# A change to a kernel

A Trainium2 kernel in raw Bass for eight cores. Each change is traced through the code before it is run; then its result is given, and at the end why.

## The inputs

The reference program's inputs, by name, type and shape, before any split over the cores:

~~~text
L0_attn_hidden_states: float32 [4, 2048, 2048]
L0_attn_w_q: float32 [128, 2048]
L0_attn_w_k: float32 [128, 2048]
L0_attn_w_v: float32 [128, 2048]
L0_attn_w_o: float32 [2048, 128]
L0_attn_gate: float32 [1]
L0_attn_M: float32 [128, 128]
L0_attn_z: float32 [128]
L0_ffn_w_gate: float32 [8192, 2048]
L0_ffn_w_up: float32 [8192, 2048]
L0_ffn_w_down: float32 [2048, 8192]
~~~

## The kernel

This version passes the check below. Parts that the changes do not touch are left out, as marked.

~~~python
import numpy as np
import concourse.bass as bass
import concourse.mybir as mybir
from concourse.bass_utils import run_bass_kernel_spmd
from contextlib import ExitStack
F32 = mybir.dt.float32
BF16 = mybir.dt.bfloat16
F16 = mybir.dt.float16
F8 = mybir.dt.float8e4
U16 = mybir.dt.uint16
Alu = mybir.AluOpType
Act = mybir.ActivationFunctionType
Axis = mybir.AxisListType
B, S, H, D, I = 4, 2048, 2048, 128, 8192
T = 1024
HT = T // 2
NC = H // 128
NG = I // 2048
EPS_ATT = 1e-6
EPS_LN = 1e-5
W_UNIT = 2.0 ** -14
A_UNIT = 2.0 ** -6
W_MAX = 6.0 * W_UNIT
A_MAX = 7.5 * A_UNIT
ROUND_512 = 1.5 * 2.0 ** 32
STICKY = 2.0 ** 110
TINY = 2.0 ** -100
SILU_SCALE = 2.0 ** 16
Y_SCALE = 2.0 ** 32
EXP_BITS = 0x7F80
ALL_BITS = 0x7FFF
KV_ORDER = (0, 1, 4, 5, 2, 3, 6, 7)
def units():
    order = [("gu", 0, t) for t in range(NC)]
    for g in range(NG):
        if g + 1 < NG:
            order += [("gu", g + 1, t) for t in range(NC)]
        order += [("dn", g, j) for j in range(NC // 2)]
    return order
UNITS = units()
NU = len(UNITS)
def gu_index(v):
    if 0 <= v < NU and UNITS[v][0] == "gu":
        return UNITS[v][1] * NC + UNITS[v][2]
    return None
def dn_index(v):
    if 0 <= v < NU and UNITS[v][0] == "dn":
        return (UNITS[v][1] * (NC // 2) + UNITS[v][2]) * 4
    return None
def gu_unit(n):
    return [v for v in range(NU) if gu_index(v) == n][0]
def dn_unit(e):
    return [v for v in range(NU) if dn_index(v) == e - e % 4][0]
LAST = (NG - 1) * NC * 2
DN_ALL = NG * NC * 2
def part_buffer(e):
    return e % 2 if e % (2 * NC) < 4 else e % 4
def part_uses(e, b):
    return sum(1 for k in range(e) if part_buffer(k) == b)
def slots_to_quantize(u):
    if not 0 <= u < NU:
        return []
    kind, g, t = UNITS[u]
    if kind == "gu" and g > 0:
        return [(g - 1) * NC + t]
    if kind == "dn" and g == NG - 2:
        return [(NG - 1) * NC + 2 * t, (NG - 1) * NC + 2 * t + 1]
    return []
def build_program():
    nc = bass.Bass("TRN2", target_bir_lowering=False)
    xown = nc.dram_tensor("xown", [NC, 128, T], F32, kind="ExternalInput").ap()
    xprev = nc.dram_tensor("xprev", [NC, 128, T], F32, kind="ExternalInput").ap()
    wqA = nc.dram_tensor("wqA", [128, H], F32, kind="ExternalInput").ap()
    wkA = nc.dram_tensor("wkA", [128, H], F32, kind="ExternalInput").ap()
    wvA = nc.dram_tensor("wvA", [128, H], F32, kind="ExternalInput").ap()
    woA = nc.dram_tensor("woA", [128, H], F32, kind="ExternalInput").ap()
    Mm = nc.dram_tensor("Mm", [D, D], F32, kind="ExternalInput").ap()
    zv = nc.dram_tensor("zv", [D, 1], F32, kind="ExternalInput").ap()
    gate = nc.dram_tensor("gate", [128, 1], F32, kind="ExternalInput").ap()
    cflag = nc.dram_tensor("cflag", [128, 1], F32, kind="ExternalInput").ap()
    umask = nc.dram_tensor("umask", [128, 128], F32, kind="ExternalInput").ap()
    identf = nc.dram_tensor("identf", [128, 128], F32, kind="ExternalInput").ap()
    swapf = nc.dram_tensor("swapf", [128, 128], F32, kind="ExternalInput").ap()
    onesh = nc.dram_tensor("onesh", [128, 128], F32, kind="ExternalInput").ap()
    wgA = nc.dram_tensor("wgA", [NG, NC, 128, H], F32, kind="ExternalInput").ap()
    wuA = nc.dram_tensor("wuA", [NG, NC, 128, H], F32, kind="ExternalInput").ap()
    wdA = nc.dram_tensor("wdA", [NG, NC, 128, H], F32, kind="ExternalInput").ap()
    yout = nc.dram_tensor("y", [8, 128, H], F32, kind="ExternalOutput").ap()
    resd = nc.dram_tensor("resd", [NC // 2, 128, 8, 2, 128], F32, kind="Internal").ap()
    with ExitStack() as st:
        sem = lambda n: st.enter_context(nc.semaphore(n))
        sb = lambda n, shp, dt=F32: st.enter_context(nc.sbuf_tensor(n, shp, dt))
        XQ = sb("XQ", [128, NC * T], BF16)
        INTER = sb("INTER", [128, NC * T])
        IQ = sb("IQ", [128, NC * T], BF16)
        WST = [sb("WST0", [128, 4096]), sb("WST1", [128, 4096])]
        ABS = sb("ABS", [128, 4096], BF16)
        Y16 = sb("Y16", [128, 4096], F16)
        WQ = [sb("WQ0", [128, 4096], BF16), sb("WQ1", [128, 4096], BF16)]
        YB = sb("YB", [128, 2 * HT])
        IM = sb("IM", [128, 4 * T], BF16)
        IABS, IRUN, IEM, IINV = (IM[:, i * T:(i + 1) * T] for i in range(4))
        Q8 = sb("Q8", [128, T], F8)
        AM = [sb("AM0", [128, 256], BF16), sb("AM1", [128, 256], BF16)]
        AMX = sb("AMX", [128, 256], BF16)
        WEM = sb("WEM", [128, 256], BF16)
        WINV = sb("WINV", [128, 256], BF16)
        swapb = sb("swapb", [128, 128], BF16)
        bank = [st.enter_context(nc.psum_tensor(f"bank{i}", [128, 512], F32)) for i in range(8)]
        psP, psI = bank[6], bank[7]
        kvbank = lambda k: bank[k % 4][:, (k // 4) * 256:(k // 4 + 1) * 256]
        rbank = (bank[3], bank[4], bank[5], bank[7])
        turn_bank = lambda n: (bank[0], bank[3], bank[4], bank[5])[n % 4] if n < NC else psI
        islot = lambda t: INTER[:, t * T:(t + 1) * T]
        ihalf = lambda t, hf: INTER[:, t * T + hf * HT:t * T + (hf + 1) * HT]
        ps = lambda p: bank[p % 6]
# ... lines 117 to 121 left out
        lobf = lambda ap: ap.bitcast(BF16).rearrange("p (n two) -> p n two", two=2)[:, :, 0]
        wtile = lambda v, i: WST[v % 2][:, i * 2048:(i + 1) * 2048]
        pair3 = lambda ap: ap.rearrange("p (i c m) -> p i c m", i=2, m=128)
        part = [YB[:, 0:HT], YB[:, HT:2 * HT], IABS[:].bitcast(F32), IRUN[:].bitcast(F32)]
        ypart = lambda e: part[part_buffer(e)]
        words = lambda a, n: IQ[:, 2 * a:2 * (a + n)].bitcast(F32)
        halfs = lambda a, n: IQ[:, 2 * a:2 * a + n]
        mwords = lambda a, n: IM[:, 2 * a:2 * (a + n)].bitcast(F32)
# ... lines 130 to 159 left out
        yt = INTER[:].rearrange("p (j k m) -> p j k m", k=8, m=256)
# ... lines 161 to 164 left out
        avg = [YB[:, 644 + 16 * b:648 + 16 * b] for b in range(4)]
        fvar = [YB[:, 648 + 16 * b:650 + 16 * b] for b in range(4)]
        fstd = [YB[:, 650 + 16 * b:652 + 16 * b] for b in range(4)]
        off = YB[:, 704:712]
        yres = [words(2048 * k, 2048) for k in range(4)] + [WST[k // 2][:, (k % 2) * 2048:(k % 2 + 1) * 2048] for k in range(4)]
        d_const = sem("d_const")
        d_turn = [sem(f"d_turn{i}") for i in range(6)]
        d_wat = [sem(f"d_wat{i}") for i in range(4)]
        d_x = [sem(f"d_x{c}") for c in range(NC)]
        d_w = [[sem(f"d_w{s}{i}") for i in range(2)] for s in range(2)]
        d_acc = [sem(f"d_acc{i}") for i in range(4)]
        d_rl = [sem(f"d_rl{j}") for j in range(NC // 2)]
        d_out = sem("d_out")
        wat_cast, w_sum, w_mean, cst_bf, neg_set, zero_set, gate_sig, gate_two = (
# ... lines 179 to 201 left out
        iq_y, iq_c, iq_o = sem("iq_y"), sem("iq_c"), sem("iq_o")
        dn_mm, dn_cp, dn_add = sem("dn_mm"), sem("dn_cp"), sem("dn_add")
        t_mm, t_cp = sem("t_mm"), sem("t_cp")
        y_sq, y_tot, y_avg, y_msq, y_var, y_rec, y_std, y_off, y_nrm_s, y_nrm_v = (
            sem("y_sq"), sem("y_tot"), sem("y_avg"), sem("y_msq"), sem("y_var"), sem("y_rec"), sem("y_std"),
            sem("y_off"), sem("y_nrm_s"), sem("y_nrm_v"))
        def multiplied(h, v):
            if gu_index(v) is not None:
                h.wait_ge(gu_mm, 2 * gu_index(v) + 2)
            else:
                h.wait_ge(dn_mm, dn_index(v) + 4)
        def down_read(h, n):
            h.wait_ge(dn_cp, min(n, LAST))
            if n > LAST:
                h.wait_ge(dn_add, 2 * (n - LAST))
        def bank_read(h, p):
            if p >= 0:
                if gu_index(p // 4) is not None:
                    h.wait_ge(i_mul, 2 * gu_index(p // 4) + (p % 4) // 2 + 1)
                else:
                    down_read(h, dn_index(p // 4) + p % 4 + 1)
        with nc.Block() as blk:
            @blk.sync
            def _(h):
                def load(v, i):
                    kind, g, t = UNITS[v]
                    if kind == "gu":
                        src = (wgA, wuA)[i][g, t]
                    else:
                        src = wdA[g, 2 * t + i]
                    if v >= 2:
                        h.wait_ge(w_y, 2 * (v - 2) + i + 1)
                    h.dma_start(out=wtile(v, i), in_=src).then_inc(d_w[v % 2][i], 16)
                def load_xp(c):
                    if c >= 8:
                        h.wait_ge(wat_cast, (c - 8) // 2 + 1)
                    h.dma_start(out=islot(c), in_=xprev[c]).then_inc(d_x[c], 16)
# ... lines 239 to 269 left out
                for n in range(2 * NC):
                    h.wait_ge(t_cp, n + 1)
                    c, hf = n % NC, n // NC
                    h.dma_start(out=resd[c // 2][:, 4 * hf:4 * hf + 4, c % 2, :],
                                in_=turned[n % 6].rearrange("p (k m) -> p k m", m=128)).then_inc(d_turn[n % 6], 16)
                for v in range(5, NU):
                    for i in range(2):
                        load(v, i)
                    if UNITS[v - 4][0] == "dn" and UNITS[v - 4][1] == NG - 2:
                        j = UNITS[v - 4][2]
                        e = (NG - 2) * NC * 2 + 4 * j
                        h.wait_ge(iq_y, (NG - 1) * NC + 2 * j + 2)
                        for k in range(e, e + 4):
                            h.wait_ge(d_acc[part_buffer(k)], 16 * (part_uses(k, part_buffer(k)) + 1))
                        h.dma_start(out=yt[:, j], in_=resd[j].rearrange("p k i m -> p k (i m)")).then_inc(d_rl[j], 16)
                for k in range(8):
                    if k % 2 == 0:
                        h.wait_ge(y_nrm_s, k // 2 + 1)
                    else:
                        h.wait_ge(y_nrm_v, k // 2 + 1)
                    h.dma_start(out=yout[k], in_=yres[k]).then_inc(d_out, 16)
                h.wait_ge(d_out, 16 * 8)
            @blk.tensor
            def _(h):
                def perm_weights(v):
                    h.wait_ge(w_am, v + 1)
                    if v >= 1:
                        h.wait_ge(w_max, v)
                    h.matmul(psP[:, (v % 2) * 256:(v % 2 + 1) * 256], swapb[:], AM[v % 2][:],
                             start=True, stop=True).then_inc(w_perm, 1)
                def perm_x(hf):
                    h.wait_ge(x_run, (hf + 1) * (NC - 1))
                    if hf > 0:
                        h.wait_ge(x_max, hf)
                    h.matmul(psI[:], swapb[:], IRUN[:, hf * HT:(hf + 1) * HT], start=True, stop=True).then_inc(x_perm, 1)
                def perm_inter(g, hf):
                    h.wait_ge(i_run, (g + 1) * (NC - 1))
                    if hf > 0 or g > 0:
                        h.wait_ge(i_max, 2 * g + hf)
                    h.matmul(psI[:], swapb[:], IRUN[:, hf * HT:(hf + 1) * HT], start=True, stop=True).then_inc(i_perm, 1)
                def turn(n):
                    c, hf = n % NC, n // NC
                    tb = turn_bank(n)
                    h.wait_ge(ln_nrm, n + 1)
                    if n >= NC:
                        h.wait_ge(t_cp, n)
                    elif n >= 4:
                        h.wait_ge(t_cp, n - 3)
                    for q in range(4):
                        mm = h.transpose(tb[:, q * 128:(q + 1) * 128], ihalf(c, hf)[:, q * 128:(q + 1) * 128], ident_s)
                    mm.then_inc(t_mm, 1)
                def clear_kv():
                    for k in range(4):
                        h.matmul(bank[k][:], zeros[:, 0:128], zeros, start=True, stop=False)
# ... lines 324 to 421 left out
                for n in range(NC):
                    turn(n)
                perm_x(1)
                h.wait_ge(ln_var, 2)
                h.wait_ge(t_cp, NC)
                h.wait_ge(w_q, 2)
                for c in range(NC):
                    h.wait_ge(xq_o, c + 1)
# ... lines 430 to 433 left out
                                      start=(c == 0), stop=(c == NC - 1))
                        if c == NC - 1:
                            mm.then_inc(gu_mm, 1)
                    turn(NC + c)
                bank_read(h, 1)
                for c in range(NC):
                    xs = XQ[:, c * T + HT:c * T + 2 * HT]
# ... lines 441 to 444 left out
                for v in range(2, NU):
# ... lines 446 to 467 left out
                    else:
# ... lines 469 to 471 left out
                        for b in range(4):
                            e = e0 + b
                            bank_read(h, 4 * v + b - 6)
                            if b == 0:
                                h.wait_ge(iq_o, (g + 1) * NC)
                            for q in range(2):
                                k = 2 * b + q
                                dst = psD(e)[:, q * 256:(q + 1) * 256].rearrange("p (i m) -> p i m", i=2)
                                for c in range(NC):
                                    mm = h.matmul(dst, src[:, c * T + k * 128:c * T + (k + 1) * 128], w3[:, :, c, :],
                                                  start=(c == 0), stop=(c == NC - 1))
                            mm.then_inc(dn_mm, 1)
                            if b == 2 and after_group:
                                perm_inter(UNITS[v - 1][1], 0)
                            if b == 3:
                                if after_group:
                                    perm_inter(UNITS[v - 1][1], 1)
                                if v + 2 < NU:
                                    perm_weights(v + 2)
            @blk.scalar
            def _(h):
                def weight_abs(v, i):
                    h.wait_ge(d_w[v % 2][i], 16 * (v // 2 + 1))
                    if v >= 1:
                        h.wait_ge(w_am, v)
                    h.activation(ABS[:, i * 2048:(i + 1) * 2048], hi_of(wtile(v, i)), Act.Abs).then_inc(w_abs, 1)
                def weight_sticky(v, i):
                    h.activation(lobf(wtile(v, i)), lo16(wtile(v, i)), Act.Copy, scale=STICKY).then_inc(w_stk, 1)
                def silu(n, hf):
                    h.wait_ge(gu_mm, 2 * n + hf + 1)
                    if n >= NC:
                        h.wait_ge(iq_y, n - NC + 1)
                    elif n == 0 and hf == 0:
                        h.wait_ge(xq_y, NC)
                    h.activation(ihalf(n % NC, hf), psG(n, hf)[:], Act.Silu, scale=SILU_SCALE).then_inc(i_silu, 1)
                def inter_abs(n):
                    g, t = n // NC, n % NC
                    h.wait_ge(i_mul, 2 * n + 2)
                    if t == 0:
                        if g == 0:
                            h.wait_ge(x_inv, 2)
                        else:
                            h.wait_ge(i_inv, g)
                        if g >= 2:
                            h.wait_ge(d_acc[3], 16 * part_uses((g - 1) * 2 * NC, 3))
                        dst = IRUN
                    else:
                        if n >= 2:
                            h.wait_ge(i_run, g * (NC - 1) + t - 1)
                        if t == 1 and g >= 2:
                            h.wait_ge(d_acc[2], 16 * part_uses((g - 1) * 2 * NC, 2))
                        dst = IABS
                    h.activation(dst[:], hi_of(islot(t)), Act.Abs).then_inc(i_abs, 1)
                def down_copy(e):
                    h.wait_ge(dn_mm, e + 1)
                    b, g = part_buffer(e), e // (2 * NC)
                    if part_uses(e, b) > 0:
                        h.wait_ge(d_acc[b], 16 * part_uses(e, b))
                    if b == 2:
                        h.wait_ge(i_run, (g + 2) * (NC - 1))
                    if b == 3:
                        h.wait_ge(i_inv, g + 2)
                    h.activation(ypart(e), psD(e)[:], Act.Copy, scale=Y_SCALE).then_inc(dn_cp, 1)
                def y_square(e):
                    j, b = (e - LAST) // 4, (e - LAST) % 4
                    if e == LAST:
                        for i in range(2):
                            h.wait_ge(d_acc[i], 16 * part_uses(LAST, i))
                    for k in (2 * b, 2 * b + 1):
                        h.wait_ge(dn_add, 8 * j + k + 1)
                        if 8 * j + k >= 2:
                            h.wait_ge(y_sq, 8 * j + k - 1)
                        h.activation(junk[k % 2], yt[:, j, k, :], Act.Square, accum_out=ysum(k, 1, j)).then_inc(y_sq, 1)
                def turn_copy(n):
                    h.wait_ge(t_mm, n + 1)
                    if n >= 6:
                        h.wait_ge(d_turn[n % 6], 16 * (n // 6))
                    elif n < 4:
                        h.wait_ge(r_mm, 2 * NC)
                    h.activation(turned[n % 6], turn_bank(n)[:], Act.Copy).then_inc(t_cp, 1)
                def cast_xp(c):
                    h.wait_ge(d_x[c], 16)
                    h.activation(xbf(c), islot(c), Act.Copy).then_inc(xp_cast, 1)
                def square(n):
                    h.wait_ge(r_ev, n + 1)
                    if n >= 4:
                        h.wait_ge(ln_sum, n - 3)
                    h.activation(lsq[n % 4], ihalf(n % NC, n // NC), Act.Square).then_inc(r_sq, 1)
                def root(hf):
                    h.wait_ge(ln_rec, hf + 1)
                    h.activation(rstd[hf], var[hf], Act.Sqrt).then_inc(ln_std, 1)
                def norm_abs(hf, c):
                    n = hf * NC + c
                    h.wait_ge(ln_nrm, n + 1)
                    if c == 0:
                        dst = IRUN[:, hf * HT:(hf + 1) * HT]
                    else:
                        if c >= 3:
                            h.wait_ge(x_run, hf * (NC - 1) + c - 2)
                        elif hf > 0:
                            h.wait_ge(x_run, NC - 1)
                        dst = IABS[:, (c % 2) * HT:(c % 2 + 1) * HT]
                    h.activation(dst, hi_of(ihalf(c, hf)), Act.Abs).then_inc(x_abs, 1)
# ... lines 575 to 623 left out
                h.wait_ge(o_tr, 8)
                h.activation(obf[:, HT:2 * HT], bank[0][:], Act.Copy).then_inc(o_cp, 1)
                for n in range(4):
                    square(n)
# ... lines 628 to 639 left out
                for c in range(NC):
                    norm_abs(1, c)
                    turn_copy(c)
                weight_sticky(3, 0)
                for c in range(NC):
                    turn_copy(NC + c)
                    if c == 7:
                        weight_sticky(3, 1)
                silu(0, 0)
                silu(0, 1)
                inter_abs(0)
                silu(1, 0)
                for v in range(3, NU + 2):
                    w, u = v - 2, v - 1
                    if gu_index(w) is not None:
                        silu(gu_index(w), 1)
                    elif dn_index(w) is not None and w < NU - 1:
                        for e in range(dn_index(w) + 2, dn_index(w) + 4):
                            (down_copy if e < LAST else y_square)(e)
                    if v + 1 < NU:
                        weight_abs(v + 1, 0)
                    if gu_index(w) is not None:
                        inter_abs(gu_index(w))
                    if v + 1 < NU:
                        weight_abs(v + 1, 1)
                    if gu_index(u) is not None:
                        silu(gu_index(u), 0)
                    elif dn_index(u) is not None and u < NU - 1:
                        e = dn_index(u)
                        (down_copy if e < LAST else y_square)(e)
                    if v + 1 < NU:
                        weight_sticky(v + 1, 0)
                    if dn_index(u) is not None and u < NU - 1:
                        e = dn_index(u) + 1
                        (down_copy if e < LAST else y_square)(e)
                    if v + 1 < NU:
                        weight_sticky(v + 1, 1)
                for b in range(4):
                    y_square(DN_ALL - 4 + b)
                    h.wait_ge(y_rec, b + 1)
                    h.activation(fstd[b], fvar[b], Act.Sqrt).then_inc(y_std, 1)
                    h.wait_ge(y_off, b + 1)
                    h.wait_ge(iq_o, NG * NC)
                    h.activation(yres[2 * b].rearrange("p (j m) -> p j m", m=256), yt[:, :, 2 * b, :], Act.Identity,
                                 bias=off[:, b:b + 1], scale=fstd[b][:, 0:1]).then_inc(y_nrm_s, 1)
            @blk.vector
            def _(h):
                def tree1(v):
                    a = pair3(ABS[:])
                    h.wait_ge(w_abs, 2 * v + 2)
                    h.tensor_tensor(a[:, :, 0:8], a[:, :, 0:8], a[:, :, 8:16], Alu.max).then_inc(w_l1, 1)
                def tree2(v):
                    a = pair3(ABS[:])
                    h.wait_ge(w_l1, v + 1)
                    h.tensor_tensor(a[:, :, 0:4], a[:, :, 0:4], a[:, :, 4:8], Alu.max).then_inc(w_l2, 1)
                def tree3(v):
                    a = pair3(ABS[:])
                    h.wait_ge(w_l2, v + 1)
                    h.tensor_tensor(a[:, :, 0:2], a[:, :, 0:2], a[:, :, 2:4], Alu.max).then_inc(w_l3, 1)
                def tree4(v):
                    a = pair3(ABS[:])
                    h.wait_ge(w_l3, v + 1)
                    if v >= 2:
                        h.wait_ge(w_max, v - 1)
                        h.wait_ge(w_perm, v - 1)
                    h.tensor_tensor(AM[v % 2][:].rearrange("p (i m) -> p i m", m=128), a[:, :, 0], a[:, :, 1],
                                    Alu.max).then_inc(w_am, 1)
                def weight_max(v):
                    h.wait_ge(w_perm, v + 1)
                    h.scalar_tensor_tensor(AMX[:], AM[v % 2][:], TINY, psP[:, (v % 2) * 256:(v % 2 + 1) * 256],
                                           Alu.max, Alu.max).then_inc(w_max, 1)
                def weight_pow(v):
                    h.wait_ge(w_max, v + 1)
                    if v > 0:
                        h.wait_ge(w_q, v)
                    h.tensor_scalar(WINV[:].bitcast(U16), AMX[:].bitcast(U16), ALL_BITS, EXP_BITS,
                                    Alu.bitwise_xor, Alu.bitwise_and).then_inc(w_inv, 1)
                    h.tensor_single_scalar(WEM[:].bitcast(U16), AMX[:].bitcast(U16), EXP_BITS,
                                           Alu.bitwise_and).then_inc(w_em, 1)
                def weight_div(v, i):
                    h.wait_ge(w_inv, v + 1)
                    h.wait_ge(w_stk, 2 * v + i + 1)
                    inv = WINV[:, i * 128:(i + 1) * 128].unsqueeze(1).broadcast_to([128, NC, 128])
                    h.scalar_tensor_tensor(Y16[:, i * 2048:(i + 1) * 2048].rearrange("p (c m) -> p c m", m=128),
                                           wtile(v, i).rearrange("p (c m) -> p c m", m=128), W_UNIT * 2.0, inv,
                                           Alu.mult, Alu.mult).then_inc(w_y, 1)
                def weight_round(v):
                    h.wait_ge(w_y, 2 * v + 2)
                    h.tensor_scalar(Y16[:].bitcast(U16), Y16[:].bitcast(U16), ROUND_512, -ROUND_512,
                                    Alu.add, Alu.add).then_inc(w_mag, 1)
                def weight_clip(v):
                    h.wait_ge(w_mag, v + 1)
                    h.tensor_scalar(Y16[:], Y16[:], W_MAX, -W_MAX, Alu.min, Alu.max).then_inc(w_clip, 1)
                def weight_mul(v):
                    h.wait_ge(w_clip, v + 1)
                    h.wait_ge(w_em, v + 1)
                    if v >= 2:
                        multiplied(h, v - 2)
                    em = WEM[:].rearrange("p (i m) -> p i m", m=128).unsqueeze(2).broadcast_to([128, 2, NC, 128])
                    h.tensor_tensor(pair3(WQ[v % 2][:]), pair3(Y16[:]), em, Alu.mult).then_inc(w_q, 1)
                def x_scale(hf):
                    sl = slice(hf * HT, (hf + 1) * HT)
                    h.wait_ge(x_perm, hf + 1)
                    h.scalar_tensor_tensor(IRUN[:, sl], IRUN[:, sl], TINY, psI[:], Alu.max, Alu.max).then_inc(x_max, 1)
                    h.wait_ge(x_max, hf + 1)
                    h.tensor_single_scalar(IEM[:, sl].bitcast(U16), IRUN[:, sl].bitcast(U16), EXP_BITS,
                                           Alu.bitwise_and).then_inc(x_em, 1)
                    h.tensor_scalar(IINV[:, sl].bitcast(U16), IRUN[:, sl].bitcast(U16), ALL_BITS, EXP_BITS,
                                    Alu.bitwise_xor, Alu.bitwise_and).then_inc(x_inv, 1)
                def x_div(c):
                    h.wait_ge(x_inv, 2)
                    if c > 0:
                        h.wait_ge(xq_c, c)
                    h.scalar_tensor_tensor(Q8[:], islot(c), A_UNIT * 2.0, IINV[:], Alu.mult, Alu.mult,
                                           saturate=False).then_inc(xq_y, 1)
                def x_clip(c):
                    h.wait_ge(xq_y, c + 1)
                    h.tensor_scalar(xbf(c), Q8[:], A_MAX, -A_MAX, Alu.min, Alu.max).then_inc(xq_c, 1)
                def x_mul(c):
                    h.wait_ge(xq_c, c + 1)
                    h.wait_ge(x_em, 2)
                    h.tensor_tensor(xbf(c), xbf(c), IEM[:], Alu.mult).then_inc(xq_o, 1)
# ... lines 762 to 776 left out
                def inter_dst(k):
                    return (XQ if k // NC == NG - 1 else IQ)[:, (k % NC) * T:(k % NC + 1) * T]
                def inter_div(k):
                    h.wait_ge(i_inv, k // NC + 1)
                    if k > 0:
                        h.wait_ge(iq_c, k)
                    h.scalar_tensor_tensor(Q8[:], islot(k % NC), A_UNIT * 2.0, IINV[:], Alu.mult, Alu.mult,
                                           saturate=False).then_inc(iq_y, 1)
                def inter_clip(k):
                    g, t = k // NC, k % NC
                    h.wait_ge(iq_y, k + 1)
                    if t == 0 and 1 <= g < NG - 1:
                        h.wait_ge(dn_mm, 2 * NC * g)
                    if t == 0 and g == NG - 1:
                        h.wait_ge(gu_mm, 2 * NC * NG)
                    h.tensor_scalar(inter_dst(k), Q8[:], A_MAX, -A_MAX, Alu.min, Alu.max).then_inc(iq_c, 1)
                def inter_mul(k):
                    h.wait_ge(iq_c, k + 1)
                    h.wait_ge(i_em, k // NC + 1)
                    h.tensor_tensor(inter_dst(k), inter_dst(k), IEM[:], Alu.mult).then_inc(iq_o, 1)
                def mul(n, hf):
                    dst = ihalf(n % NC, hf)
                    h.wait_ge(i_silu, 2 * n + hf + 1)
                    h.tensor_tensor(dst, dst, psU(n, hf)[:], Alu.mult).then_inc(i_mul, 1)
                def run_max(n):
                    g, t = n // NC, n % NC
                    if t == 0:
                        return
                    h.wait_ge(i_abs, n + 1)
                    if t > 1:
                        h.wait_ge(i_run, g * (NC - 1) + t - 1)
                    h.tensor_tensor(IRUN[:], IRUN[:], IABS[:], Alu.max).then_inc(i_run, 1)
                def y_add(e):
                    j, b = (e - LAST) // 4, (e - LAST) % 4
                    h.wait_ge(dn_mm, e + 1)
                    h.wait_ge(d_rl[j], 16)
                    if e == LAST:
                        for i in range(2):
                            h.wait_ge(d_acc[i], 16 * part_uses(LAST, i))
                    for q in range(2):
                        k = 2 * b + q
                        h.scalar_tensor_tensor(yt[:, j, k, :], psD(e)[:, q * 256:(q + 1) * 256], Y_SCALE, yt[:, j, k, :],
                                               Alu.mult, Alu.add, accum_out=ysum(k, 0, j)).then_inc(dn_add, 1)
                def y_statistics(b):
                    h.wait_ge(y_sq, 8 * (NC // 2) - 6 + 2 * b)
                    h.wait_ge(dn_add, 8 * (NC // 2) - 6 + 2 * b)
                    h.tensor_reduce(tot[b], sums[:, 32 * b:32 * (b + 1)].rearrange("p (r j) -> p r j", j=8), Axis.X,
                                    Alu.add).then_inc(y_tot, 1)
                    h.wait_ge(y_tot, b + 1)
                    h.tensor_single_scalar(avg[b], tot[b], 1.0 / H, Alu.mult).then_inc(y_avg, 1)
                    h.wait_ge(y_avg, b + 1)
                    mean, square = avg[b][:, 0:4:2], avg[b][:, 1:4:2]
                    h.tensor_tensor(tot[b][:, 0:2], mean, mean, Alu.mult).then_inc(y_msq, 1)
                    h.wait_ge(y_msq, b + 1)
                    h.scalar_tensor_tensor(fvar[b], square, EPS_LN, tot[b][:, 0:2], Alu.add, Alu.subtract).then_inc(y_var, 1)
                    h.wait_ge(y_var, b + 1)
                    h.reciprocal(fvar[b], fvar[b]).then_inc(y_rec, 1)
                    h.wait_ge(y_std, b + 1)
                    h.scalar_tensor_tensor(off[:, b:b + 1], avg[b][:, 0:1], -1.0, fstd[b][:, 0:1], Alu.mult,
                                           Alu.mult).then_inc(y_off, 1)
                def quantize(v):
                    weight_max(v)
                    weight_pow(v)
                    weight_div(v, 0)
                    weight_div(v, 1)
                    weight_round(v)
                    weight_clip(v)
                def tree(v):
                    tree1(v)
                    tree2(v)
                    tree3(v)
                    tree4(v)
                def kv_sigma(i):
                    k = KV_ORDER[i]
                    h.wait_ge(k_exp, i + 1)
                    h.tensor_single_scalar(pex[i % 2], pex[i % 2], 1.0, Alu.min).then_inc(k_min, 1)
                    h.wait_ge(k_min, i + 1)
                    h.scalar_tensor_tensor(skm[k], kvbank(k)[:, 0:128], 0.0, pex[i % 2], Alu.max, Alu.add).then_inc(k_sig, 1)
                def scan(k):
                    pa, po = bank[4 + k % 2], bank[6 + k % 2]
# ... lines 857 to 881 left out
                def mean_low(hf):
                    h.wait_ge(m_hi, hf + 1)
                    h.tensor_tensor(mlo[hf], bank[1 + hf][:], mhi[hf], Alu.subtract).then_inc(m_lo, 1)
                def variance(hf):
                    h.wait_ge(ln_sum, (hf + 1) * NC)
                    h.tensor_single_scalar(var[hf], bank[1 + hf][:], EPS_LN, Alu.add).then_inc(ln_var, 1)
                    h.wait_ge(ln_var, hf + 1)
                    h.reciprocal(var[hf], var[hf]).then_inc(ln_rec, 1)
                def norm_run(hf, c):
                    n, sl = hf * (NC - 1) + c, slice(hf * HT, (hf + 1) * HT)
                    h.wait_ge(x_abs, hf * NC + c + 1)
                    if c > 1:
                        h.wait_ge(x_run, n - 1)
                    h.tensor_tensor(IRUN[:, sl], IRUN[:, sl], IABS[:, (c % 2) * HT:(c % 2 + 1) * HT],
                                    Alu.max).then_inc(x_run, 1)
# ... lines 897 to 990 left out
                for v in range(3, NU + 2):
                    w, u = v - 2, v - 1
                    slots = slots_to_quantize(u)
                    group_ends = gu_index(w) is not None and gu_index(w) % NC == NC - 1
                    if gu_index(w) is not None:
                        mul(gu_index(w), 1)
                    elif dn_index(w) is not None and w < NU - 1:
                        for e in range(dn_index(w) + 2, dn_index(w) + 4):
                            if e >= LAST:
                                y_add(e)
                    if group_ends:
                        if v < NU:
                            weight_max(v)
# ... lines 1004 to 1033 left out
                    else:
# ... lines 1035 to 1041 left out
                            inter_clip(k)
                        if v < NU:
                            weight_div(v, 0)
                        for k in slots[:1]:
                            inter_mul(k)
                        for k in slots[1:]:
                            inter_div(k)
# ... lines 1049 to 1068 left out
                            weight_mul(v)
                    if gu_index(u) is not None:
                        mul(gu_index(u), 0)
                    elif dn_index(u) is not None and u < NU - 1:
                        for e in range(dn_index(u), dn_index(u) + 2):
                            if e >= LAST:
                                y_add(e)
                for b in range(4):
                    y_add(DN_ALL - 4 + b)
                    y_statistics(b)
                    k = 2 * b + 1
                    h.tensor_scalar(yres[k].rearrange("p (j m) -> p j m", m=256), yt[:, :, k, :], avg[b][:, 2:3],
                                    fstd[b][:, 1:2], Alu.subtract, Alu.mult).then_inc(y_nrm_v, 1)
            @blk.gpsimd
            def _(h):
                for i in range(6):
                    h.wait_ge(d_turn[i], 16 * len(range(i, 2 * NC, 6)))
                for e in range(LAST):
                    j, b = (e // 4) % (NC // 2), e % 4
                    if e >= 2 * NC and j == 0 and b == 0:
                        for i in range(4):
                            h.wait_ge(d_acc[i], 16 * part_uses(e, i))
                    h.wait_ge(dn_cp, e + 1)
                    h.dma_start(out=resd[j][:, 2 * (e % 4):2 * (e % 4) + 2].rearrange("p k i m -> p (k i m)"), in_=ypart(e),
                                accum_op=Alu.add).then_inc(d_acc[part_buffer(e)], 16)
    return nc
_NC_CACHE = [None]
def rows_of_h(a):
    a = a.reshape((64, 2, 16) + a.shape[1:])
    return np.moveaxis(a, (2, 1, 0), (0, 1, 2)).reshape((16, 128) + a.shape[3:])
# ... lines 1099 to 1109 left out
    def up_tiles(w):
        w = f(w).reshape(NG, 64, 2, 16, 64, 2, 16)
        return np.ascontiguousarray(w.transpose(0, 3, 5, 4, 6, 2, 1)).reshape(NG, NC, 128, H)
    def down_tiles(w):
        w = f(w).reshape(64, 2, 16, NG, 64, 2, 16)
        return np.ascontiguousarray(w.transpose(3, 2, 5, 4, 6, 1, 0)).reshape(NG, NC, 128, H)
# ... lines 1116 to 1141 left out
~~~

## The check

Each version is built for the chip and then run in the instruction-level simulator with its race detector on. The run must end, and the outputs must be finite and agree with the reference within bounds. A version can fail by a data race, a semaphore race, a deadlock, NaN or inf, wrong values, a read of memory that it has not written, or a refusal by the build. The simulator fills memory that was never written with NaN and refuses most reads of bytes that still belong to an earlier tile. The race detector takes semaphore waits and drains, with what follows from them, as order. Queue order serves between TensorE's matmuls and transposes, except in the row-tile case below; on another engine it does not order a compute instruction's write after an earlier compute instruction's read, whatever the distance. It also counts as data races, when nothing orders them, two engines on one PSUM bank and 32-partition quadrant, reads included; two matmuls from different row tiles of one tiling mode into one bank and quadrant; and two Pool instructions in which different Q7 cores both read or both write the same 16 partitions, the cores being counted from each operand's start partition. A wait on an engine's compute instruction covers its earlier compute instructions. Most reads of SBUF or PSUM bytes last written under another tensor's name are refused, padding included.

## Change 1, to the kernel above

~~~diff
--- before.py
+++ after.py
@@ -54,9 +54,9 @@
 LAST = (NG - 1) * NC * 2
 DN_ALL = NG * NC * 2
 def part_buffer(e):
-    return e % 2 if e % (2 * NC) < 4 else e % 4
+    return (e // 2) % 2
 def part_uses(e, b):
-    return sum(1 for k in range(e) if part_buffer(k) == b)
+    return sum(1 for k in range(0, e - e % 2, 2) if part_buffer(k) == b)
 def slots_to_quantize(u):
     if not 0 <= u < NU:
         return []
@@ -110,7 +110,7 @@
         psP, psI = bank[6], bank[7]
         kvbank = lambda k: bank[k % 4][:, (k // 4) * 256:(k // 4 + 1) * 256]
         rbank = (bank[3], bank[4], bank[5], bank[7])
-        turn_bank = lambda n: (bank[0], bank[3], bank[4], bank[5])[n % 4] if n < NC else psI
+        turn_bank = lambda n: (bank[0], bank[3], bank[4], bank[5])[n % 4] if n < NC + 8 else psI
         islot = lambda t: INTER[:, t * T:(t + 1) * T]
         ihalf = lambda t, hf: INTER[:, t * T + hf * HT:t * T + (hf + 1) * HT]
         ps = lambda p: bank[p % 6]
@@ -122,8 +122,9 @@
         lobf = lambda ap: ap.bitcast(BF16).rearrange("p (n two) -> p n two", two=2)[:, :, 0]
         wtile = lambda v, i: WST[v % 2][:, i * 2048:(i + 1) * 2048]
         pair3 = lambda ap: ap.rearrange("p (i c m) -> p i c m", i=2, m=128)
-        part = [YB[:, 0:HT], YB[:, HT:2 * HT], IABS[:].bitcast(F32), IRUN[:].bitcast(F32)]
-        ypart = lambda e: part[part_buffer(e)]
+        part = [YB[:], IM[:, 0:2 * T].bitcast(F32)]
+        ypair = lambda e: part[part_buffer(e)]
+        ypart = lambda e: ypair(e)[:, (e % 2) * HT:(e % 2 + 1) * HT]
         words = lambda a, n: IQ[:, 2 * a:2 * (a + n)].bitcast(F32)
         halfs = lambda a, n: IQ[:, 2 * a:2 * a + n]
         mwords = lambda a, n: IM[:, 2 * a:2 * (a + n)].bitcast(F32)
@@ -172,7 +173,7 @@
         d_wat = [sem(f"d_wat{i}") for i in range(4)]
         d_x = [sem(f"d_x{c}") for c in range(NC)]
         d_w = [[sem(f"d_w{s}{i}") for i in range(2)] for s in range(2)]
-        d_acc = [sem(f"d_acc{i}") for i in range(4)]
+        d_acc = [sem(f"d_acc{i}") for i in range(2)]
         d_rl = [sem(f"d_rl{j}") for j in range(NC // 2)]
         d_out = sem("d_out")
         wat_cast, w_sum, w_mean, cst_bf, neg_set, zero_set, gate_sig, gate_two = (
@@ -279,7 +280,7 @@
                         j = UNITS[v - 4][2]
                         e = (NG - 2) * NC * 2 + 4 * j
                         h.wait_ge(iq_y, (NG - 1) * NC + 2 * j + 2)
-                        for k in range(e, e + 4):
+                        for k in (e, e + 2):
                             h.wait_ge(d_acc[part_buffer(k)], 16 * (part_uses(k, part_buffer(k)) + 1))
                         h.dma_start(out=yt[:, j], in_=resd[j].rearrange("p k i m -> p k (i m)")).then_inc(d_rl[j], 16)
                 for k in range(8):
@@ -311,7 +312,7 @@
                     c, hf = n % NC, n // NC
                     tb = turn_bank(n)
                     h.wait_ge(ln_nrm, n + 1)
-                    if n >= NC:
+                    if n >= NC + 8:
                         h.wait_ge(t_cp, n)
                     elif n >= 4:
                         h.wait_ge(t_cp, n - 3)
@@ -422,8 +423,10 @@
                 for n in range(NC):
                     turn(n)
                 perm_x(1)
+                for n in range(NC, NC + 8):
+                    turn(n)
                 h.wait_ge(ln_var, 2)
-                h.wait_ge(t_cp, NC)
+                h.wait_ge(t_cp, NC + 8)
                 h.wait_ge(w_q, 2)
                 for c in range(NC):
                     h.wait_ge(xq_o, c + 1)
@@ -434,7 +437,8 @@
                                       start=(c == 0), stop=(c == NC - 1))
                         if c == NC - 1:
                             mm.then_inc(gu_mm, 1)
-                    turn(NC + c)
+                    if c < 8:
+                        turn(NC + 8 + c)
                 bank_read(h, 1)
                 for c in range(NC):
                     xs = XQ[:, c * T + HT:c * T + 2 * HT]
@@ -480,14 +484,13 @@
                                 for c in range(NC):
                                     mm = h.matmul(dst, src[:, c * T + k * 128:c * T + (k + 1) * 128], w3[:, :, c, :],
                                                   start=(c == 0), stop=(c == NC - 1))
+                                    if b == 2 and after_group and (q, c) == (0, 4):
+                                        perm_inter(UNITS[v - 1][1], 0)
+                                    if b == 2 and after_group and (q, c) == (1, 8):
+                                        perm_inter(UNITS[v - 1][1], 1)
+                                if b == 3 and q == 0 and v + 2 < NU:
+                                    perm_weights(v + 2)
                             mm.then_inc(dn_mm, 1)
-                            if b == 2 and after_group:
-                                perm_inter(UNITS[v - 1][1], 0)
-                            if b == 3:
-                                if after_group:
-                                    perm_inter(UNITS[v - 1][1], 1)
-                                if v + 2 < NU:
-                                    perm_weights(v + 2)
             @blk.scalar
             def _(h):
                 def weight_abs(v, i):
@@ -513,13 +516,13 @@
                         else:
                             h.wait_ge(i_inv, g)
                         if g >= 2:
-                            h.wait_ge(d_acc[3], 16 * part_uses((g - 1) * 2 * NC, 3))
+                            h.wait_ge(d_acc[1], 16 * part_uses((g - 1) * 2 * NC, 1))
                         dst = IRUN
                     else:
                         if n >= 2:
                             h.wait_ge(i_run, g * (NC - 1) + t - 1)
                         if t == 1 and g >= 2:
-                            h.wait_ge(d_acc[2], 16 * part_uses((g - 1) * 2 * NC, 2))
+                            h.wait_ge(d_acc[1], 16 * part_uses((g - 1) * 2 * NC, 1))
                         dst = IABS
                     h.activation(dst[:], hi_of(islot(t)), Act.Abs).then_inc(i_abs, 1)
                 def down_copy(e):
@@ -527,16 +530,14 @@
                     b, g = part_buffer(e), e // (2 * NC)
                     if part_uses(e, b) > 0:
                         h.wait_ge(d_acc[b], 16 * part_uses(e, b))
-                    if b == 2:
+                    if b == 1:
                         h.wait_ge(i_run, (g + 2) * (NC - 1))
-                    if b == 3:
                         h.wait_ge(i_inv, g + 2)
                     h.activation(ypart(e), psD(e)[:], Act.Copy, scale=Y_SCALE).then_inc(dn_cp, 1)
                 def y_square(e):
                     j, b = (e - LAST) // 4, (e - LAST) % 4
                     if e == LAST:
-                        for i in range(2):
-                            h.wait_ge(d_acc[i], 16 * part_uses(LAST, i))
+                        h.wait_ge(d_acc[0], 16 * part_uses(LAST, 0))
                     for k in (2 * b, 2 * b + 1):
                         h.wait_ge(dn_add, 8 * j + k + 1)
                         if 8 * j + k >= 2:
@@ -640,48 +641,58 @@
                 for c in range(NC):
                     norm_abs(1, c)
                     turn_copy(c)
+                for n in range(NC, NC + 8):
+                    turn_copy(n)
                 weight_sticky(3, 0)
-                for c in range(NC):
-                    turn_copy(NC + c)
-                    if c == 7:
-                        weight_sticky(3, 1)
+                for n in range(NC + 8, 2 * NC):
+                    turn_copy(n)
+                weight_sticky(3, 1)
                 silu(0, 0)
                 silu(0, 1)
                 inter_abs(0)
                 silu(1, 0)
                 for v in range(3, NU + 2):
                     w, u = v - 2, v - 1
+                    last = dn_index(w) is not None and dn_index(w) >= LAST
                     if gu_index(w) is not None:
                         silu(gu_index(w), 1)
-                    elif dn_index(w) is not None and w < NU - 1:
-                        for e in range(dn_index(w) + 2, dn_index(w) + 4):
-                            (down_copy if e < LAST else y_square)(e)
+                    elif dn_index(w) is not None and not last:
+                        down_copy(dn_index(w) + 2)
                     if v + 1 < NU:
                         weight_abs(v + 1, 0)
                     if gu_index(w) is not None:
                         inter_abs(gu_index(w))
+                    elif dn_index(w) is not None and not last:
+                        down_copy(dn_index(w) + 3)
                     if v + 1 < NU:
                         weight_abs(v + 1, 1)
                     if gu_index(u) is not None:
                         silu(gu_index(u), 0)
-                    elif dn_index(u) is not None and u < NU - 1:
-                        e = dn_index(u)
-                        (down_copy if e < LAST else y_square)(e)
+                    elif dn_index(u) is not None and dn_index(u) < LAST:
+                        down_copy(dn_index(u))
+                    if last and w < NU - 1:
+                        y_square(dn_index(w))
+                        y_square(dn_index(w) + 1)
                     if v + 1 < NU:
                         weight_sticky(v + 1, 0)
-                    if dn_index(u) is not None and u < NU - 1:
-                        e = dn_index(u) + 1
-                        (down_copy if e < LAST else y_square)(e)
+                    if dn_index(u) is not None and dn_index(u) < LAST:
+                        down_copy(dn_index(u) + 1)
+                    if last and w < NU - 1:
+                        y_square(dn_index(w) + 2)
                     if v + 1 < NU:
                         weight_sticky(v + 1, 1)
+                    if last and w < NU - 1:
+                        y_square(dn_index(w) + 3)
+                h.wait_ge(iq_o, NG * NC)
                 for b in range(4):
                     y_square(DN_ALL - 4 + b)
                     h.wait_ge(y_rec, b + 1)
                     h.activation(fstd[b], fvar[b], Act.Sqrt).then_inc(y_std, 1)
                     h.wait_ge(y_off, b + 1)
-                    h.wait_ge(iq_o, NG * NC)
-                    h.activation(yres[2 * b].rearrange("p (j m) -> p j m", m=256), yt[:, :, 2 * b, :], Act.Identity,
-                                 bias=off[:, b:b + 1], scale=fstd[b][:, 0:1]).then_inc(y_nrm_s, 1)
+                    for i in range(2):
+                        h.activation(yres[2 * b][:, i * T:(i + 1) * T].rearrange("p (j m) -> p j m", m=256),
+                                     yt[:, 4 * i:4 * i + 4, 2 * b, :], Act.Identity,
+                                     bias=off[:, b:b + 1], scale=fstd[b][:, 0:1]).then_inc(y_nrm_s, 1)
             @blk.vector
             def _(h):
                 def tree1(v):
@@ -811,8 +822,7 @@
                     h.wait_ge(dn_mm, e + 1)
                     h.wait_ge(d_rl[j], 16)
                     if e == LAST:
-                        for i in range(2):
-                            h.wait_ge(d_acc[i], 16 * part_uses(LAST, i))
+                        h.wait_ge(d_acc[0], 16 * part_uses(LAST, 0))
                     for q in range(2):
                         k = 2 * b + q
                         h.scalar_tensor_tensor(yt[:, j, k, :], psD(e)[:, q * 256:(q + 1) * 256], Y_SCALE, yt[:, j, k, :],
@@ -994,10 +1004,6 @@
                     group_ends = gu_index(w) is not None and gu_index(w) % NC == NC - 1
                     if gu_index(w) is not None:
                         mul(gu_index(w), 1)
-                    elif dn_index(w) is not None and w < NU - 1:
-                        for e in range(dn_index(w) + 2, dn_index(w) + 4):
-                            if e >= LAST:
-                                y_add(e)
                     if group_ends:
                         if v < NU:
                             weight_max(v)
@@ -1042,6 +1048,8 @@
                             inter_clip(k)
                         if v < NU:
                             weight_div(v, 0)
+                        if dn_index(w) is not None and dn_index(w) >= LAST and w < NU - 1:
+                            y_add(dn_index(w) + 3)
                         for k in slots[:1]:
                             inter_mul(k)
                         for k in slots[1:]:
@@ -1069,10 +1077,9 @@
                             weight_mul(v)
                     if gu_index(u) is not None:
                         mul(gu_index(u), 0)
-                    elif dn_index(u) is not None and u < NU - 1:
-                        for e in range(dn_index(u), dn_index(u) + 2):
-                            if e >= LAST:
-                                y_add(e)
+                    elif dn_index(u) is not None and LAST <= dn_index(u) and u < NU - 1:
+                        for e in range(dn_index(u), dn_index(u) + 3):
+                            y_add(e)
                 for b in range(4):
                     y_add(DN_ALL - 4 + b)
                     y_statistics(b)
@@ -1083,14 +1090,14 @@
             def _(h):
                 for i in range(6):
                     h.wait_ge(d_turn[i], 16 * len(range(i, 2 * NC, 6)))
-                for e in range(LAST):
-                    j, b = (e // 4) % (NC // 2), e % 4
+                for e in range(0, LAST, 2):
+                    j, b = (e // 4) % (NC // 2), (e // 2) % 2
                     if e >= 2 * NC and j == 0 and b == 0:
-                        for i in range(4):
+                        for i in range(2):
                             h.wait_ge(d_acc[i], 16 * part_uses(e, i))
-                    h.wait_ge(dn_cp, e + 1)
-                    h.dma_start(out=resd[j][:, 2 * (e % 4):2 * (e % 4) + 2].rearrange("p k i m -> p (k i m)"), in_=ypart(e),
-                                accum_op=Alu.add).then_inc(d_acc[part_buffer(e)], 16)
+                    h.wait_ge(dn_cp, e + 2)
+                    h.dma_start(out=resd[j][:, 4 * b:4 * b + 4].rearrange("p k i m -> p (k i m)"), in_=ypair(e),
+                                accum_op=Alu.add).then_inc(d_acc[b], 16)
     return nc
 _NC_CACHE = [None]
 def rows_of_h(a):
~~~

### Trace

1. The diff, in order.
- `part_buffer`/`part_uses`: two buffers, each holding a pair of partial results.
- `turn_bank`, `turn`: banks 0, 3, 4, 5 serve n < NC + 8 = 24, and psI serves the rest.
- `part`, `ypair`, `ypart`: buffer 0 is all of YB, buffer 1 is IABS plus IRUN as 1024 fp32.
- `d_acc`: two semaphores. The `d_rl` reload waits for pairs e and e+2.
- Tensor: turns 16..23 come before the gate matmuls; `perm_inter` and `perm_weights` sit inside accumulation groups.
- Scalar: `inter_abs`, `down_copy` and `y_square` waits are changed; `turn_copy`, `down_copy` and `y_square` are reordered; the final normalization is two activations per b, each incrementing `y_nrm_s`.
- Vector: one `d_acc` wait in `y_add`; `y_add` of the fourth part comes after `weight_div(v, 0)`, the other three at the end of the iteration.
- Pool: one accumulating DMA per pair, incrementing `d_acc[b]`.

2. Pair counts. e = 0, 1 use buffer 0, e = 2, 3 use buffer 1, e = 4, 5 use buffer 0 again. `part_uses(4, 0)` iterates k = 0, 2 and gives 1; `part_uses(5, 0)` uses range(0, 4, 2) and also gives 1, so the odd half does not wait for its own pair. `down_copy(4)` waits `d_acc[0]` >= 16, which is the DMA of pair 0. Pool waits `dn_cp` >= e + 2, so both halves are written. LAST = 3 * 32 = 96, giving 24 uses of each buffer. The counts agree.

3. Shapes of the pair DMA. `ypair` is [128, 1024]; `resd[j][:, 4*b:4*b+4]` is 4 * 2 * 128 = 1024. YB is 2 * HT = 1024 fp32, and `IM[:, 0:2 * T]` is 2048 bf16, also 1024 fp32. They match. Group boundaries still wait for all earlier accumulates, through `for i in range(2)`, before the same resd rows are accumulated again. The Trainium skill requires waiting on the earlier DMA's semaphore there, and that wait is present.

4. Does buffer 1 overwrite IABS or IRUN too early? `down_copy(2)` waits `i_run` >= (g + 2) * 15 and `i_inv` >= g + 2. For g = 0 that is 30 and 2, the end of the second group's use. The body of `inter_scale` is left out, so its exact last reader cannot be shown; the wait is the one formerly used for IRUN. In the other direction, `inter_abs` at g = 2, t = 0 waits `d_acc[1]` >= 16 * `part_uses(32, 1)` = 16 * 8, all eight buffer 1 pairs of the first down group. That side closes.

5. Can `down_copy(2)` deadlock on `i_inv`? `perm_inter(..., 0)` and `(..., 1)` are now issued within b == 2, at (q, c) = (0, 4) and (1, 8). The second waits `i_max` for the first, a Vector product that does not need the current `dn_mm`. Both are issued before part 2's last matmul, and `down_copy(2)` comes an iteration later on Scalar. The printed lines show no cycle; the Vector placement of `inter_scale` is left out.

6. Inserted matmuls inside open groups: `perm_inter` writes psI, bank 7, and `perm_weights` writes psP, bank 6. The down outputs use `psD`, whose definition is left out, while `ps` covers only banks 0..5. A `start` in bank 6 or 7 clears bits in that bank alone, so an accumulation in banks 0..5 is untouched.

7. Turns. Turn 16 uses bank 0 after `t_cp` >= 13, the copy of turn 12 from the same bank. Turn 23 waits `t_cp` >= 20. Then `h.wait_ge(t_cp, NC + 8)` = 24 frees banks 0, 3, 4 and 5 before the gate matmuls. Turn 24 uses psI after `t_cp` >= 24; the `xq_o` wait implies `x_div`, which waits `x_inv` 2, so psI's earlier reader is done. Scalar copies 16..23, then 24..31. Inside the matmul loop `turn(NC + 8 + c)` for c < 8 covers 24..31. All 32 are counted.

8. Last down group. For unit u, Vector issues parts 0..2 at the end of iteration u + 1 and part 3 in iteration u + 2, so `dn_add` stays in e order. Scalar does all four squares in iteration u + 2. Part 3's `y_add` follows `weight_div(v, 0)`, which needs `weight_sticky(v, 0)` from Scalar's previous iteration, so there is no cycle. PE at part 1 of a unit needs part 3 of the unit two before, added in the middle of the previous Vector iteration; also no cycle. u = NU - 1 is excluded and handled after the loop.

9. YB as statistics scratch: `y_square(LAST)` and `y_add(LAST)` wait `d_acc[0]` >= 16 * 24, the last DMA reading YB. Buffer 1 is in IM; the printed statistics are in YB. Where `ysum`, `sums` and `junk` lie is left out.

10. Final normalization. Formerly one activation per b wrote `yres[2*b]` and raised `y_nrm_s` by 1. Now `for i in range(2)` writes columns 0..1023, then 1024..2047, each with `.then_inc(y_nrm_s, 1)`. The values run b = 0: 1, 2; b = 1: 3, 4; b = 2: 5, 6; b = 3: 7, 8. Do the sync waits follow? The diff's sync hunk ends at `for k in range(8):` as context, and the body remains `h.wait_ge(y_nrm_s, k // 2 + 1)`.

11. By hand: k = 0 waits 1, reached after the first half only, then `h.dma_start(out=yout[k], in_=yres[k])` reads all 2048 columns while Scalar writes columns 1024..2047. k = 2 waits 2, which is the end of b = 0; `yres[2]` is written only at 3 and 4. k = 4 waits 3 and needs 6; k = 6 waits 4 and needs 8.

12. Is there another order? The odd k between them wait `y_nrm_v`. k = 1 waits 1, Vector's store for b = 0, which follows `y_std` 1 and not Scalar's second half. k = 3 likewise follows `y_std` 2, which can bound only k = 4 and later, and never orders b = 1's stores before the k = 2 DMA. The k = 0 DMA comes before every such wait. Scalar's second activation has no wait on a DMA. So reader and writer of `yres[0]` are unordered on every schedule.

13. Which kind? The bytes of `yres[0]` and `yres[2]` belong to IQ and were written earlier under that name, so a stale read is not refused as unwritten. The semaphore has one incrementing engine in order, so the wait itself is not ambiguous. Wrong values would follow, but the detector meets the unordered SBUF write and DMA read first.

14. Ranking: certain on every schedule is the output DMA against the second half-activation, with the later even rows behind it. Steps 2 to 9 show no earlier fault in printed lines. The forecast is a data race on `yres` in SBUF.

Verdict before the run: it fails with a data race (chance of passing: 3 in 100).

### Result

The version failed with a data race.

~~~text
RaceCondition: Single-core race (core 0)
READ(IQ) without proper synchronization with prior op WRITE(IQ) which is Activation instruction #904, but this READ is only synchronized with Activation instructions through #903. The current op is SDMA packets on HWDGE queue of SP (qSPDynamicHW) engines 0,1,2,3,4,5,6,7,8,9,10,11,12,13,14,15 (#278 on engine 0).
Prior Instruction I-12713 : ACT Activation out=[dt.float32@IQ_set+1024:[[8192, 128], [1, 1024]]] in=[dt.float32@INTER_set+8192:[[16384, 128], [2048, 4], [1, 256]], dt.float32@YB_set+704:[[1024, 128], [1, 1]], dt.float32@YB_set+650:[[1024, 128], [1, 1]], 0] func=ActivationFunctionType.Identity  update:S[y_nrm_s]++1
Current Instruction I-593 :  SP DMACopy out=[dt.float32@y_set:[[2048, 128], [1, 2048]]] in=[dt.float32@IQ_set:[[8192, 128], [1, 2048]]] queue=qSPDynamicHW mode=Copy oob_is_err=True cce_op=AluOpType.bypass single_packet=False ant_dge_precooked=True  update:S[d_out]+=16
~~~

## Trying a fix

Steps 10 and 11 found this fault: the READ is the SP copy I-593 of `yres[0]` into `y_set`, and the unordered WRITE is I-12713, Activation #904 at `IQ_set+1024`, the second half for b = 0. The wait for 1 reaches only #903, while `y_nrm_s` now rises twice per b.

~~~diff
--- before.py
+++ after.py
@@ -286,5 +286,5 @@
                 for k in range(8):
                     if k % 2 == 0:
-                        h.wait_ge(y_nrm_s, k // 2 + 1)
+                        h.wait_ge(y_nrm_s, k + 2)
                     else:
                         h.wait_ge(y_nrm_v, k // 2 + 1)
~~~

Even k = 0, 2, 4, 6 now wait for 2, 4, 6, 8, exactly the counts after the second half of each `yres[k]`, and Scalar raises the semaphore eight times, so no wait is out of reach. `y_nrm_v` still rises once per odd row. Scalar waits on no output DMA, so no cycle arises. The remaining risk is a fault in the reordered last group or behind left-out lines; the first run got as far as the output DMA, which makes that small. Chance of passing: 92 in 100.

The patched version passed the check.

The pass confirms that waits of 2, 4, 6 and 8 close the race; the patched version was not run on a chip. The patch cures the fault: each DMA waits for the two halves it reads and no more. Both half-activations stay. The waits for k = 2, 4 and 6 were mended by the same line, and no run tested them alone.

## Why change 1 failed

The deciding rule comes from the message and the check: a DMA's read is ordered after a compute write only by semaphore waits and drains, with what follows from them, and here they cover only Activation instructions through #903. Before the change the same wait stood with a single activation over the whole row, so one increment meant one full row.

A chip could be harmed too (not run). The Trainium skill's page "Trainium Architecture — The Big Picture" describes engines as ordered only through semaphores, so the DMA can send out old bytes. For `yres[2]`, the wait for 2 is met before either of its halves is written.

The trace in hindsight. The forecast was right. Steps 10 and 11 decided it, and they hold; step 12 ruled out a path through `y_nrm_v`. Steps 1 and 6 are wrong to place `perm_weights` inside an open accumulation group: it is issued after the `for c` loop of q = 0 at b = 3, between that group's last matmul and the first of q = 1. Only the two `perm_inter` calls sit inside groups. The slip does not touch the fault. The first run confirms the pair on `yres[0]`. Steps 4, 5, 6 and 9 lean on left-out lines (`inter_scale`, `psD`, the scratch names). The first message does not settle those doubts, but the patched version passes and leaves those places alone. The trace's further finding, the later even rows, was never reported by itself; the patched version waits for 4, 6 and 8 there.

To carry over. When one instruction that increments a semaphore is split into several, recount every wait on that semaphore, including waits on other engines that the diff shows only as context or not at all.
